# A change to a kernel

A Trainium2 kernel in raw Bass. Each change is traced through the code before it is run; then its result is given, and at the end why.

## The inputs

From the reference program:

~~~python
kernel_name = 'mk_seq_postln_d4_jaxref_r8_ce08e7'
~~~

The reference program's inputs, by name, type and shape:

~~~text
L0_attn_x: float32 [4, 1024, 128]
L0_attn_W_in: float32 [128, 128]
L0_attn_W_router: float32 [4, 128]
L0_attn_W_kv: float32 [256, 128]
L0_attn_W_beta: float32 [128, 128]
L0_attn_b_beta: float32 [4, 32]
L0_attn_W_q: float32 [32, 128]
L0_attn_W_out: float32 [128, 32]
L0_ffn_cn_w1: float32 [128, 128]
L0_ffn_cn_b1: float32 [128]
L0_ffn_cn_w2: float32 [128, 64]
L0_ffn_cn_b2: float32 [64]
L0_ffn_cn_w3: float32 [64, 32]
L0_ffn_cn_b3: float32 [32]
L0_ffn_cn_w4: float32 [32, 1]
L0_ffn_cn_b4: float32 [1]
L0_ffn_gc_w1: float32 [128, 64]
L0_ffn_gc_b1: float32 [64]
L0_ffn_gc_w2: float32 [64, 32]
L0_ffn_gc_b2: float32 [32]
L0_ffn_gc_w3: float32 [32, 1]
L0_ffn_gc_b3: float32 [1]
L0_ffn_adaptive_range: float32 [1]
L1_attn_pre_norm_w: float32 [128]
L1_attn_conv_w: float32 [128, 1, 4]
L1_attn_conv_b: float32 [128]
L1_attn_w_a: float32 [128, 128]
L1_attn_w_i: float32 [128, 128]
L1_attn_w_v: float32 [128, 128]
L1_attn_out_proj_w: float32 [128, 128]
L1_attn_decay_bias: float32 [128]
L1_attn_ffn_norm_w: float32 [128]
L1_attn_w_gate_up: float32 [1024, 128]
L1_attn_w_down: float32 [128, 512]
L1_ffn_weights: float32 [128, 128]
L1_ffn_scale: float32 [128]
L1_ffn_bias: float32 [128]
L2_attn_W_in: float32 [128, 136]
L2_attn_b_in: float32 [136]
L2_attn_W_g: float32 [136, 8]
L2_attn_b_g: float32 [8]
L2_attn_W_out: float32 [136, 128]
L2_attn_b_out: float32 [128]
L2_ffn_w_gate: float32 [352, 128]
L2_ffn_w_up: float32 [352, 128]
L2_ffn_w_down: float32 [128, 352]
L3_attn_ln1_w: float32 [2, 128]
L3_attn_ln2_w: float32 [2, 128]
L3_attn_x_maa: float32 [2, 128]
L3_attn_w_maa: float32 [2, 128]
L3_attn_k_maa: float32 [2, 128]
L3_attn_v_maa: float32 [2, 128]
L3_attn_r_maa: float32 [2, 128]
L3_attn_g_maa: float32 [2, 128]
L3_attn_tm_w1: float32 [2, 128, 160]
L3_attn_tm_w2: float32 [2, 5, 32, 128]
L3_attn_td_w1: float32 [2, 128, 64]
L3_attn_td_w2: float32 [2, 64, 128]
L3_attn_time_decay: float32 [2, 2, 64]
L3_attn_time_first: float32 [2, 2, 64]
L3_attn_Wr: float32 [2, 128, 128]
L3_attn_Wk: float32 [2, 128, 128]
L3_attn_Wv: float32 [2, 128, 128]
L3_attn_Wo: float32 [2, 128, 128]
L3_attn_Wg: float32 [2, 128, 128]
L3_attn_gn_w: float32 [2, 128]
L3_attn_gn_b: float32 [2, 128]
L3_attn_ck_maa: float32 [2, 128]
L3_attn_cr_maa: float32 [2, 128]
L3_attn_cWk: float32 [2, 128, 384]
L3_attn_cWv: float32 [2, 384, 128]
L3_attn_cWr: float32 [2, 128, 128]
L3_attn_ln_out_w: float32 [128]
L3_ffn_Wqkv: float32 [6, 128, 3072]
L3_ffn_q_scale: float32 [6, 64]
L3_ffn_k_scale: float32 [6, 64]
L3_ffn_Wo: float32 [6, 1024, 128]
L3_ffn_ln_g: float32 [6, 128]
L3_ffn_ln_b: float32 [6, 128]
L3_ffn_W1: float32 [6, 128, 682]
L3_ffn_b1: float32 [6, 682]
L3_ffn_W2: float32 [6, 341, 128]
L3_ffn_b2: float32 [6, 128]
~~~

## The kernel

This version passes the check below. Parts that the changes do not touch are left out, as marked.

~~~python
from contextlib import ExitStack
import numpy as np
import concourse.bass as bass
import concourse.mybir as mybir
F32 = mybir.dt.float32
U32 = mybir.dt.uint32
ALU = mybir.AluOpType
ACT = mybir.ActivationFunctionType
AX = mybir.AxisListType.X
P = 128
BATCH, SEQ = 4, 1024
TOK = BATCH * SEQ
# ... lines 13 to 22 left out
class Engine:
    def __init__(self, name, eng, sems, known, found):
        self.name, self.eng, self.sems, self.known, self.found = name, eng, sems, known, found
        self.layer, self.n, self.loops = None, 0, {}
    def enter(self, layer, bias=0):
        self.layer, self.n = layer, bias
# ... lines 29 to 41 left out
    def loaded(self, label=None):
        self.n += 15
        return self.did(label)[0], 16
    def last(self):
        return self._value(self.layer, self.name, tuple(self.loops), self.n, 0, None)
    def after(self, *label, back=0, of=None, layer=None):
        key = (layer or self.layer, *label)
        if self.known is None:
            return self.sems[layer or self.layer, self.name], 1
        return self._value(*self.known.at[key], back, of)
    def _value(self, layer, name, loops, n, back, of):
# ... lines 53 to 55 left out
        if back:
            of = of or loops[-1]
            n -= back * self.known.per[layer, name, of][0]
# ... lines 59 to 67 left out
    def turns(self, loop, count, also=()):
# ... lines 69 to 94 left out
STEPS = 32
# ... lines 96 to 102 left out
LAYERS = ["cells", "coupling", "recurrence", "binary", "scan", "fp4", "rwkv", "entry", "local", "exit"]
# ... lines 104 to 182 left out
class Core:
    def __init__(self, nc, ctx, ins, out, places, known, found, layers):
# ... lines 185 to 187 left out
        self.sems.update({(a, e): ctx.enter_context(nc.semaphore(f"{a}_{e}_landed"))
                          for a in ("entry", "local", "exit") for e in STREAMS})
# ... lines 190 to 198 left out
        self.dram = ins
# ... lines 200 to 213 left out
    def w(self, layer, name, a=0, n=None):
# ... lines 215 to 217 left out
    def fill(self, e, ring, implied=False):
# ... lines 219 to 224 left out
        elif ring.per_turn is not None:
            e.eng.wait_ge(*e.after("drained", ring.name, ring.phase, k - n + ring.per_turn, back=1))
# ... lines 227 to 238 left out
    def norm_pe(self, e, tag, src, sq, ready, centre=True, mean="mean"):
        if centre:
            for t in range(TILES):
                e.eng.wait_ge(*e.after(*ready, t))
                self.product(e, self.to_dve, [(self.c(mean), src[:, tok(t)])])
# ... lines 244 to 246 left out
    def norm_act(self, e, tag, src, sq, ready, eps, centre=True):
        for t in range(TILES):
# ... lines 249 to 252 left out
            self.nc.scalar.activation(sq[:, tok(t)], src[:, tok(t)], ACT.Square).then_inc(*e.did((tag, "squares", t)))
# ... lines 254 to 262 left out
    def norm_dve(self, e, tag, src, sq, dst, ready, scale=None, centre=True):
        if centre:
            for t in range(TILES):
                e.eng.wait_ge(*e.after(*ready, t))
                bank, label = self.drain(e, self.to_dve)
                self.nc.vector.tensor_tensor(src[:, tok(t)], src[:, tok(t)], bank, ALU.subtract).then_inc(
                    *e.did(label))
                e.found.at[(e.layer, tag, "centred", t)] = e.found.at[(e.layer, *label)]
        for t in range(TILES):
            e.eng.wait_ge(*e.after(tag, "rstd", t))
            if scale is None:
                self.nc.vector.tensor_tensor(dst[:, tok(t)], src[:, tok(t)], sq[:, tok(t)], ALU.mult).then_inc(
                    *e.did((tag, "x", t)))
            else:
                self.nc.vector.scalar_tensor_tensor(dst[:, tok(t)], src[:, tok(t)], scale, sq[:, tok(t)],
# ... lines 278 to 280 left out
    def begin(self, e, layer, bias=0):
        before = "setup" if layer == self.layers[0] else self.layers[self.layers.index(layer) - 1]
# ... lines 283 to 294 left out
    st = core.b[7]
# ... lines 296 to 308 left out
def cells_tensor(core, e):
# ... lines 310 to 357 left out
    with e.turns("time", SEQ // STEPS):
        for s in range(STEPS):
            at = lambda x, h: x[:, h * HALF:(h + 1) * HALF]
            pe.wait_ge(*(e.after("kS", s - 1) if s else e.after("kS", STEPS - 1, back=1)))
# ... lines 362 to 364 left out
            for h in range(PARTS):
                pe.wait_ge(*(e.after("kT", s - 1, h) if s else e.after("kT", STEPS - 1, h, back=1)))
# ... lines 367 to 369 left out
            if s > 0:
                pe.wait_ge(*e.after("S", s - 1, PARTS - 1))
                if s == 1:
                    pe.wait_ge(*e.after("qd_c"))
                    pe.wait_ge(*e.after("out", back=1))
                nc.tensor.matmul(out_bank[:, (s - 1) * 4:s * 4], u["S"][s % 2], u["qd_c"][:, (s - 1) * 4:s * 4],
                                 start=True, stop=True, skip_group_check=True).then_inc(*e.did(("Sq", s - 1)))
            if s + 1 < STEPS:
                if s >= 1:
                    pe.wait_ge(*e.after("outer", s - 1, PARTS - 1))
                else:
                    pe.wait_ge(*e.after("outer", STEPS - 1, PARTS - 1, back=1))
                if (s + 1) % 4 == 0:
                    pe.wait_ge(*e.after("xrep", (s + 1) // 4, back=1))
                values(s + 1, ("v", s + 1))
            g, m = (s // 4 - 1) % G, s % 4
            if m == 0:
                pe.wait_ge(*e.after("xrep", g, back=int(s < 4)))
                pe.wait_ge(*e.after("beta", (g - 2) % G, back=int(s < 8)))
# ... lines 389 to 411 left out
def cells_scalar(core, e):
# ... lines 413 to 430 left out
    def repeat_x(g, start, label, turn=None):
        src = u["xp"][:, start:start + TOK].rearrange("p (b t) -> p t b", b=BATCH)
        src = src[:, 0:4, :] if turn is None else src[:, bass.ds(turn * STEPS, 4), :]
        nc.scalar.activation(u["xrep"][:, 4 * g:4 * g + 4, :].rearrange("p s (b j) -> p s b j", b=BATCH),
                             src.unsqueeze(3).broadcast_to([P, 4, BATCH, 32]), ACT.Copy).then_inc(*e.did(label))
# ... lines 436 to 442 left out
    with e.turns("time", SEQ // STEPS) as turn:
        for s in range(STEPS):
# ... lines 445 to 453 left out
            if s % 4 == 0:
                g = (s // 4 - 2) % G
                act.wait_ge(*e.after("bS", 4 * g + 3, back=int(s < 8)))
                act.wait_ge(*e.after("logits", g, back=int(s < 4)))
# ... lines 458 to 467 left out
def cells_vector(core, e):
# ... lines 469 to 494 left out
    for h in range(2):
        bank, label = core.drain(e, core.to_dve)
        qd = u["qd"][:, 0:TOK].rearrange("p (t b) -> p t b", b=BATCH)[:, h * TILE:(h + 1) * TILE, :]
        tt(qd, bank.unsqueeze(2).broadcast_to([P, TILE, BATCH]),
           core.c("own_seq").unsqueeze(1).broadcast_to([P, TILE, BATCH]), ALU.mult).then_inc(*e.did(label))
# ... lines 500 to 522 left out
    tt(lg, lg, row[0].unsqueeze(1).broadcast_to([P, BLK, SEQ]), ALU.subtract).then_inc(*e.did("lmax"))
# ... lines 524 to 539 left out
    tt(wt, wt, row[0].unsqueeze(1).broadcast_to([P, BLK, SEQ]), ALU.mult).then_inc(*e.did())
# ... lines 541 to 548 left out
    tt(wt, wt, row[1].unsqueeze(1).broadcast_to([P, BLK, SEQ]), ALU.mult).then_inc(*e.did())
# ... lines 550 to 557 left out
    def spread(v, s, h):
        return v[:, NB * h:NB * h + NB, s].unsqueeze(2).broadcast_to([P, NB, NST])
    cut = lambda a, h: a[:, h * HALF:(h + 1) * HALF].rearrange("p (n i) -> p n i", n=NB)
    with e.turns("time", SEQ // STEPS) as turn:
# ... lines 562 to 565 left out
        dve.wait_ge(*e.after("aS", STEPS - 1, back=1))
# ... lines 567 to 571 left out
        dve.wait_ge(*e.after("Sq", STEPS - 1, back=1))
        nc.vector.tensor_scalar(u["qd_c"], u["qd"][:, bass.ds(turn * (STEPS * BATCH), STEPS * BATCH)], 1.0, None,
                                ALU.mult).then_inc(*e.did("qd_c"))
        for s in range(STEPS):
# ... lines 576 to 588 left out
            for h in range(PARTS):
# ... lines 590 to 592 left out
                elif s == 0:
                    dve.wait_ge(*e.after("Sq", STEPS - 2, back=1))
# ... lines 595 to 630 left out
def cells_pool(core, e):
# ... lines 632 to 636 left out
    with e.turns("time", SEQ // STEPS) as turn:
        for s in range(STEPS):
            S = u["S"][s % 2]
            for h in range(PARTS):
                pool.wait_ge(*(e.after("S", s - 1, h) if s else e.after("S", STEPS - 1, h, back=1)))
            if s % 4 == 0:
                pool.wait_ge(*e.after("beta", s // 4, back=int(s // 4 < G - 2)))
            nc.gpsimd.tensor_tensor(u["bS"], S, u["beta"][:, s, :], ALU.mult).then_inc(*e.did(("bS", s)))
            by = lambda v: v[:, :, s].unsqueeze(2).broadcast_to([P, BLK, NST])
# ... lines 646 to 699 left out
def coupling_vector(core, e):
# ... lines 701 to 714 left out
    for c in range(CYCLES):
        src = b[5] if c else core.x
        for t in range(TILES):
# ... lines 718 to 724 left out
            nc.vector.tensor_tensor(b[5][:, tok(t)], b[4][:, tok(t)], src[:, tok(t)], ALU.add).then_inc(
# ... lines 726 to 793 left out
def recurrence_vector(core, e):
# ... lines 795 to 843 left out
    for s in range(BATCH):
# ... lines 845 to 864 left out
        tt(chunks(b[0], s), chunks(b[0], s), sm[:, 64:64 + n].unsqueeze(2).broadcast_to([P, n, CHUNK]),
# ... lines 866 to 978 left out
def round_fp4(core, e, tag, mag, sign, out, other, n, weights_of_sign=True):
# ... lines 980 to 983 left out
    scale, inverse = sm[:, 0:k], sm[:, 1024:1024 + k]
    blocks = lambda a: a.rearrange("p (k i) -> p k i", i=QBLK)
    spread = lambda a: a.unsqueeze(2).broadcast_to([P, k, QBLK])
# ... lines 987 to 991 left out
    nc.vector.reciprocal(inverse, scale).then_inc(*e.did())
    chain()
    tt(blocks(mag), blocks(mag), spread(inverse), ALU.mult).then_inc(*e.did())
# ... lines 995 to 1159 left out
RL, HS, WC = 2, 64, 16
# ... lines 1161 to 1179 left out
def rwkv_tensor(core, e):
# ... lines 1181 to 1184 left out
    for r in range(RL):
# ... lines 1186 to 1202 left out
        for d in range(WC):
            for t in range(TILES):
                pe.wait_ge(*e.after(f"{r}pair", d, t))
                n = (TILE // WC) * (WC - d)
                src = b[7][:, tok(t)] if d == 0 else b[7][:, tok(t)].rearrange("p (c s) -> p c s", s=WC)[:, :, d:WC]
                core.product(e, core.to_dve, [(core.c("block64"), src)], cols=n)
# ... lines 1209 to 1250 left out
def rwkv_scalar(core, e):
# ... lines 1252 to 1256 left out
    for r in range(RL):
# ... lines 1258 to 1295 left out
        for s in range(BATCH):
            for j in range(8):
# ... lines 1298 to 1301 left out
                nc.scalar.activation(m, bank[:, P:2 * P].unsqueeze(1).broadcast_to([P, PER_TILE, P]),
# ... lines 1303 to 1306 left out
                for half in range(2):
                    bank, label = core.drain(e, core.to_act)
                    src = bank.rearrange("p (c v) -> p c v", v=P)
                    dst = b[6 + s % 2][:, (j * 8 + half * 4) * HS:(j * 8 + half * 4 + 4) * HS].rearrange(
                        "p (c v) -> p c v", v=HS)
                    nc.scalar.activation(dst[0:64], src[0:64, :, 0:64], ACT.Copy).then_inc(*e.did())
                    nc.scalar.activation(dst[64:P], src[64:P, :, 64:P], ACT.Copy).then_inc(*e.did(label))
# ... lines 1314 to 1327 left out
def rwkv_vector(core, e):
# ... lines 1329 to 1345 left out
    for r in range(RL):
# ... lines 1347 to 1411 left out
        for s in range(BATCH):
            cs = C[:, seq(s)].rearrange("p (c s) -> p c s", s=WC)
            tt(T[:, seq(s)].rearrange("p (c s) -> p c s", s=WC), cs,
               cs[:, :, WC - 1:WC].broadcast_to([P, CH_SEQ, WC]), ALU.subtract).then_inc(*e.did((f"{r}toend", s)))
            alias((f"{r}pair_done", s), (f"{r}toend", s))
        nc.vector.tensor_copy(core.small2[:, 0:RCH].unsqueeze(2), ends).then_inc(*e.did(f"{r}ends"))
# ... lines 1418 to 1423 left out
        def masked(s, j):
            m = sm[:, (j % 2) * 1024:(j % 2 + 1) * 1024].rearrange("p (c v) -> p c v", c=PER_TILE)
            dve.wait_ge(*e.after(f"{r}vcopy", s, j))
            tt(m, m, core.c("own_chunk").unsqueeze(2).broadcast_to([P, PER_TILE, P]), ALU.mult).then_inc(
# ... lines 1428 to 1505 left out
DEPTH, HEADS, HEAD, WIN = 6, 16, 64, 32
GROUPS = HEADS // 4
SUBS = TILE // P
HALVES = SEQ // TILE
QUARTERS, QTOK = 4, SEQ // 4
# ... lines 1511 to 1515 left out
STREAMS = ("moved", "xs", "xs2", "wk", "wq", "vo", "ffn", "keys_out", "keys_in", "queries_out", "queries_in",
# ... lines 1517 to 1535 left out
def local_layout(i):
    out = {"qk": [], "vo": [], "ffn": [], "scale": []}
    n = HEADS * HEAD
    for d in range(DEPTH):
        g = lambda k: i["L3_ffn_" + k][d]
        qkv = g("Wqkv")
        units = lambda a: a.reshape(P, GROUPS, 4, 2, 32).transpose(0, 1, 3, 2, 4).reshape(P, -1)
# ... lines 1543 to 1556 left out
class Work:
# ... lines 1558 to 1562 left out
    def fill(self, e, *name):
# ... lines 1564 to 1566 left out
        if e.known is not None:
# ... lines 1568 to 1570 left out
            elif e.loops:
                again = max(m for m in range(len(order)) if m % n == k % n)
                e.eng.wait_ge(*e.after("freed", *order[again], back=1))
        return self.banks[k % n]
def local_buffers(core):
    b = core.b
    cut = lambda a, at, n: a[:, at:at + n]
    units = lambda a, n: a.rearrange("p (g u t) -> p g u t", u=2, t=n)
    even = core.wbuf[0]
    return dict(
        Z=b[8], Q=[units(cut(b[1], n * 2048, 2048), QTOK) for n in range(2)],
        K=[units(cut(a, 0, 2304), WIN + QTOK) for a in (b[2], b[0])],
        norms=cut(b[3], 0, 2048).rearrange("p (n g t) -> p n g t", n=2, t=QTOK),
        vo=cut(b[3], 2048, 2048).rearrange("p (r c) -> p r c", r=4),
        table=[cut(b[4], n * SEQ, SEQ) for n in range(4)],
        prob=[cut(b[5], n * 1024, 1024).rearrange("p (c k) -> p c k", c=HEADS) for n in range(2)],
        probT=[cut(b[5], (2 + n) * 1024, 1024).rearrange("p (c w q) -> p c w q", c=HEADS, w=2) for n in range(2)],
        slots=[cut(b[6], n * TILE, TILE) for n in range(8)] + [cut(b[7], n * TILE, TILE) for n in range(4)],
        wk=cut(b[7], 2048, 1024), wq=cut(b[7], 3072, 1024),
        m=[cut(a, 2304, 1024) for a in (b[2], b[0])] + [cut(core.small, n * 1024, 1024) for n in range(2)],
        sq=[cut(a, 3328, TILE) for a in (b[2], b[0])] + [cut(even, 3584 + n * TILE, TILE) for n in range(2)],
        xs=cut(core.x, 0, SEQ), xs2=cut(core.x, SEQ, SEQ),
        fsq=[cut(core.x, 2 * SEQ + n * TILE, TILE) for n in range(2)],
        normed=[cut(core.x, 3 * SEQ + n * TILE, TILE) for n in range(2)],
        gelu=[cut(even, n * TILE, TILE) for n in range(3)], gated=[cut(even, 1536 + n * TILE, TILE) for n in range(3)],
        inverse=[cut(even, 3072 + n * QTOK, QTOK) for n in range(2)], attention=cut(b[2], 3840, QTOK),
        top=[cut(core.heads, 32 * n, 16) for n in range(2)], total=[cut(core.heads, 32 * n + 16, 16) for n in range(2)],
        scales=cut(core.heads, 64, 42), scale=cut(core.heads, 106, 6),
        pairs=[cut(b[6], n * 2048, 2048) for n in range(2)], folded=[cut(b[1], 2048, 2048), cut(b[5], 0, 2048)],
        score_banks=core.bank[3:5], value_banks=core.bank[5:7], out_bank=core.bank[7],
    )
NAMES = ("K", "Q")
def earlier(f):
    return (f - 1, {}) if f else (QUARTERS - 1, {"back": 1})
def ffn_w(core, name, a=0, n=None):
    at, m, rows = core.w_at["ffn"][name]
    return core.wbuf[1][0:rows, at + a:at + (m if n is None else a + n)]
def shifted_load(sp, dst, Z, start, n, first):
    skip = 1 if first else 0
    top = sp.dma_start(dst[0:64, :], Z[0:64, bass.ds(start, n)])
    low = sp.dma_start(dst[64:P, skip:n], Z[64:P, bass.ds(start - 1 + skip, n - skip)])
    return top, low
def entry_sync(core, e):
    sp, u, d_ = e.eng, local_buffers(core), core.dram
    for sem, n in e.everything(core.layers[core.layers.index("entry") - 1] if core.layers[0] != "entry" else "setup"):
        sp.wait_ge(sem, n)
    e.enter("entry")
    st = core.streams(e)
    for s in st.values():
        s.enter("entry")
    sp.dma_start(u["Z"][:, :], core.x[:, :]).then_inc(*st["moved"].loaded())
    sp.dma_start(d_["kept"], core.x[:, :]).then_inc(*st["moved"].loaded("moved"))
    sp.dma_start(core.heads[:, 64:106], d_["scale"]).then_inc(*e.loaded("weights"))
    sp.dma_start(core.b[4][:, :], d_["tables"]).then_inc(*st["ffn"].loaded("tables"))
    sp.dma_start(u["wk"], d_["qk"][0:P, 0:1024]).then_inc(*st["wk"].loaded("wk"))
    sp.dma_start(u["wq"], d_["qk"][0:P, 1024:2048]).then_inc(*st["wq"].loaded("wq"))
    for d in range(2):
        sp.dma_start(u["pairs"][d], d_["pairs"][d * P:d * P + P, :]).then_inc(*st[f"pair{d}"].loaded(("pair", d)))
    sp.wait_ge(*st["moved"].after("moved"))
    for q in range(2):
        top, low = shifted_load(sp, u["xs"][:, q * QTOK:(q + 1) * QTOK], u["Z"], q * QTOK, QTOK, q == 0)
        top.then_inc(*st["xs"].loaded())
        low.then_inc(*st["xs"].loaded("xs" if q else None))
    for name, n in (("K", 0), ("Q", 1)):
        norms_out_in(core, st, sp, e, name, 3)
    for d in range(DEPTH):
        sp.wait_ge(*e.after("folded", d, "scalar"))
        sp.wait_ge(*e.after("folded", d, "vector"))
        sp.dma_start(d_["vo"][d * P:d * P + P, :], u["folded"][d % 2]).then_inc(*st[f"fold{d % 2}"].loaded(("stored", d)))
        if d + 2 < DEPTH:
            sp.dma_start(u["pairs"][d % 2], d_["pairs"][(d + 2) * P:(d + 3) * P, :]).then_inc(
                *st[f"pair{d % 2}"].loaded(("pair", d + 2)))
    sp.wait_ge(*st["fold0"].after("stored", DEPTH - 2))
    sp.wait_ge(*st["fold1"].after("stored", DEPTH - 1))
    sp.dma_start(core.b[3][:, 2048:4096], d_["vo"][0:P, :]).then_inc(*st["vo"].loaded("vo"))
    for s in st.values():
        s.leave()
    e.leave()
def hold(core, e, sem, value):
    e.eng.wait_ge(sem, value)
    if e.loops:
        e.eng.sem_inc(core.sems["setup", "sync_steps"], 1)
def norms_out_in(core, st, sp, e, name, f):
    u, n = local_buffers(core), NAMES.index(name)
    kind = ("keys", "queries")[n]
# ... lines 1656 to 1671 stand in the diff
        sp.wait_ge(sem, n)
    e.enter("local", bias=4096)
    e.eng.sem_inc(*e.did("weights"))
    st = core.streams(e)
    for s in st.values():
        s.enter("local", bias=4096)
    with e.turns("turn", TURNS, also=st.values()) as turn:
        for f in range(QUARTERS):
            slot = (f + 2) % 4
# ... lines 1681 to 1686 stand in the diff
            low.then_inc(*st["xs"].loaded(("xs", f)))
            norms_out_in(core, st, sp, e, "K", f)
            row = bass.ds(((turn + 1) // BATCH) * P, P)
            if f == 2:
                hold(core, e, *e.after("filled", f, "K", 3))
                sp.dma_start(u["wk"], d_["qk"][row, 0:1024]).then_inc(*st["wk"].loaded("wk"))
            norms_out_in(core, st, sp, e, "Q", f)
            if f == 2:
                hold(core, e, *e.after("filled", f, "Q", 3))
                sp.dma_start(u["wq"], d_["qk"][row, 1024:2048]).then_inc(*st["wq"].loaded("wq"))
            if f == 0:
                hold(core, e, *e.after("added", 0))
                hold(core, e, *e.after("ffn_added", 1, back=1))
                top, low = shifted_load(sp, u["xs2"], u["Z"], ((turn + 3) % BATCH) * SEQ, SEQ, True)
                top.then_inc(*st["xs2"].loaded())
                low.then_inc(*st["xs2"].loaded("xs2"))
                width = core.wsize["ffn"]
                sp.dma_start(core.wbuf[1][:, 0:width], d_["ffn"][bass.ds(((turn + 3) // BATCH) * P, P), :]).then_inc(
                    *st["ffn"].loaded("ffn"))
            if f == 3:
                hold(core, e, *e.after("value", 3, 1, 3))
                vrow = bass.ds((((turn + 1) % TURNS) // BATCH) * P, P)
                sp.dma_start(core.b[3][:, 2048:4096], d_["vo"][vrow, :]).then_inc(*st["vo"].loaded("vo"))
    for s in st.values():
        s.leave()
    e.leave()
def exit_sync(core, e):
    sp, u, d_ = e.eng, local_buffers(core), core.dram
    for sem, n in e.everything("local"):
        sp.wait_ge(sem, n)
    e.enter("exit")
    st = core.streams(e)
    for s in st.values():
        s.enter("exit")
    sp.dma_start(core.wbuf[1][:, 0:core.wsize["ffn"]], d_["ffn"][DEPTH * P:(DEPTH + 1) * P, :]).then_inc(
        *e.loaded("weights"))
    sp.dma_start(core.b[4][:, :], d_["kept"]).then_inc(*st["moved"].loaded("kept"))
    sp.wait_ge(*e.after("added", 0))
    top, low = shifted_load(sp, u["xs2"], u["Z"], (BATCH - 1) * SEQ, SEQ, True)
    top.then_inc(*st["xs2"].loaded())
    low.then_inc(*st["xs2"].loaded("xs2"))
    for s in st.values():
        s.leave()
    e.leave()
class LocalTensor:
    def __init__(self, core, e):
        self.core, self.e, self.nc, self.pe, self.u = core, e, core.nc, e.eng, local_buffers(core)
        core.work.filled = 0
    def project(self, f, name, g):
        e, pe, u, a = self.e, self.pe, self.u, (f + 1) % QUARTERS
        if g == 0 and e.layer == "local":
            if name == "K":
                pf, kw = earlier(f)
                pe.wait_ge(*e.after("xs", pf, **kw))
            if f == 3:
                pe.wait_ge(*e.after("w" + name.lower()))
        elif g == 0:
            pe.wait_ge(*e.after("xs"))
            pe.wait_ge(*e.after("cleared"))
            pe.wait_ge(*e.after("w" + name.lower()))
        bank = self.core.work.fill(e, f, name, g)
        for n in range(2):
            mm = self.nc.tensor.matmul(bank[:, n * QTOK:(n + 1) * QTOK], u["w" + name.lower()][:, (2 * g + n) * P:(2 * g + n + 1) * P],
                                       u["xs"][:, a * QTOK:(a + 1) * QTOK], start=True, stop=True)
        mm.then_inc(*e.did(("filled", f, name, g)))
    def sums(self, f, name):
        e, pe, u = self.e, self.pe, self.u
        bank = self.core.work.fill(e, f, name, "sums")
        pe.wait_ge(*e.after("squares", f, name, GROUPS - 1))
        for n in range(2):
            for g in range(GROUPS):
                mm = self.nc.tensor.matmul(bank[32 * g:32 * g + 32, 0:QTOK], self.core.c("spread"),
                                           u["sq"][g][:, n * QTOK:(n + 1) * QTOK], start=n == 0, stop=n == 1,
                                           skip_group_check=True)
        mm.then_inc(*e.did(("filled", f, name, "sums")))
    def score_masks(self, f, jj):
        e, pe, u, nc, core = self.e, self.pe, self.u, self.nc, self.core
        pf, kw = earlier(f)
        if jj == 0:
            pe.wait_ge(*e.after("scaled", pf, "Q", GROUPS - 1, **kw))
        pe.wait_ge(*(e.after("lowered", f, 0) if jj else e.after("lowered", pf, 1, **kw)))
        n = SUBS * 2 * WIN
        lo = P + (n if f == 0 and jj == 0 else 0)
        for bank in u["score_banks"]:
            nc.tensor.matmul(bank.rearrange("p (g k) -> p g k", g=2), core.half[:, 0:P],
                             core.half[:, lo:lo + n].unsqueeze(1).broadcast_to([P, 2, n]), start=True, stop=False,
# ... lines 1773 to 1790 left out
    def value(self, f, jj, win):
        e, pe, u = self.e, self.pe, self.u
        if f == 0 and jj == 0 and win == 0:
            pe.wait_ge(*e.after("vo", back=1))
# ... lines 1795 to 1799 left out
        else:
            pf, kw = earlier(f)
            pe.wait_ge(*e.after("kept", pf, 1, win + 2, **kw))
        bank = u["value_banks"][win % 2]
        for c in range(4):
            mm = self.nc.tensor.matmul(bank[32 * c:32 * c + 32, :], u["xs"][:, at:at + WIN], u["vo"][:, c],
                                       start=True, stop=True)
        mm.then_inc(*e.did(("value", f, jj, win)))
    def attend(self, q, jj):
        e, pe, u = self.e, self.pe, self.u
        if e.layer == "local":
            kw = {"back": 1} if jj and q == QUARTERS - 1 else {}
            pe.wait_ge(*e.after("turned", q, jj, **kw))
            pe.wait_ge(*e.after("kept", q, jj, 3, **kw))
            if jj == 0:
                pe.wait_ge(*e.after("added", q))
        terms = [(n, g) for n in range(2) for g in range(GROUPS)]
# ... lines 1817 to 1826 left out
    def turn_back(self, f):
# ... lines 1828 to 1832 left out
        mm.then_inc(*e.did(("back", f)))
    def mean(self, h):
        e, pe = self.e, self.pe
        bank = self.core.work.fill(e, "mean", h)
        if h == 0:
            pe.wait_ge(*e.after("xs2"))
            if e.layer == "local":
                pe.wait_ge(*e.after("cleared", back=1))
# ... lines 1841 to 1865 left out
def entry_tensor(core, e):
    core.begin(e, "entry")
    t, u = LocalTensor(core, e), local_buffers(core)
    for name in NAMES:
        for g in range(GROUPS):
            t.project(3, name, g)
        t.sums(3, name)
    for d in range(DEPTH):
        e.eng.wait_ge(*e.after("pair", d))
        for c in range(4):
            if d:
                e.eng.wait_ge(*e.after("fold", d - 1, c))
            for g in range(GROUPS):
# ... lines 1879 to 1884 left out
def entry_scalar(core, e):
# ... lines 1886 to 1888 left out
    for name in NAMES:
        for g in range(GROUPS):
            a.square(3, name, g)
        a.inverse(3, name)
# ... lines 1893 to 1901 left out
def entry_vector(core, e):
# ... lines 1903 to 1916 left out
    nc.vector.memset(u["xs"][64:P, 0:1], 0.0).then_inc(*e.did())
# ... lines 1918 to 1920 left out
    for name in NAMES:
        for g in range(GROUPS):
# ... lines 1923 to 1933 left out
def entry_pool(core, e):
    core.begin(e, "entry")
    p = LocalPool(core, e)
    for name in NAMES:
        for g in range(GROUPS):
            p.add(3, name, g)
    p.keep_last(3)
    for name in NAMES:
        for g in range(GROUPS):
            p.scale(3, name, g)
    e.leave()
def local_tensor(core, e):
    core.begin(e, "local", bias=4096)
# ... lines 1947 to 1992 left out
class LocalScalar:
    def __init__(self, core, e):
        self.core, self.e, self.nc, self.act, self.u = core, e, core.nc, e.eng, local_buffers(core)
    def square(self, f, name, g):
# ... lines 1997 to 2000 left out
        elif e.layer == "local":
            pf, kw = earlier(f)
            act.wait_ge(*e.after("filled", pf, "Q", "sums", **kw))
        self.nc.scalar.activation(u["sq"][g], self.core.work.place(e, f, name, g), ACT.Square).then_inc(
            *e.did(("squares", f, name, g)))
    def inverse(self, f, name):
        e, act, n = self.e, self.act, NAMES.index(name)
        r = self.u["inverse"][n]
# ... lines 2009 to 2011 left out
        self.nc.scalar.activation(r, r, ACT.Exp, scale=-0.5).then_inc(*e.did(("inverse", f, name)))
# ... lines 2013 to 2027 left out
    def attention(self, f):
        e, act, u = self.e, self.act, self.u
        act.wait_ge(*e.after("attended", (f - 1) % QUARTERS, 1))
        if e.layer == "local":
            pf, kw = earlier(f)
            act.wait_ge(*e.after("back", pf, **kw))
# ... lines 2034 to 2044 left out
                                  bias=self.core.c("eps5")).then_inc(*e.did(("freed", "variance", h)))
        act.wait_ge(*e.last())
        self.nc.scalar.activation(self.u["fsq"][h], self.u["fsq"][h], ACT.Exp, scale=-0.5).then_inc(
            *e.did(("frstd", h)))
    def gelus(self, h, ks):
        e, act = self.e, self.act
        self.nc.scalar.preload_act_table(ACT.Gelu)
        for k in ks:
            n = IC[k][1]
            act.wait_ge(*e.after("filled", "gate", h, k))
            if e.layer == "local" and h == 0:
                act.wait_ge(*e.after("gated", 1, k, back=1))
            elif h:
                act.wait_ge(*e.after("gated", 0, k))
            self.nc.scalar.activation(self.u["gelu"][k][0:n], self.core.work.place(e, "gate", h, k)[0:n], ACT.Gelu,
                                      bias=ffn_w(self.core, "b1gate", k, 1)[0:n]).then_inc(*e.did(("freed", "gate", h, k)))
        self.nc.scalar.preload_act_table_set(LN_EXP)
def local_scalar(core, e):
    core.begin(e, "local", bias=4096)
    a = LocalScalar(core, e)
    core.nc.scalar.preload_act_table_set(LN_EXP)
    with e.turns("turn", TURNS):
        for f in range(QUARTERS):
            for g in range(GROUPS):
                a.square(f, "K", g)
            a.keep_value(f, 0, 0)
            a.keep_value(f, 0, 1)
            a.square(f, "Q", 0)
            a.attention(f)
            a.inverse(f, "K")
            if f == 1:
                a.ffn_squares(0)
                a.ffn_squares(1)
            for g in range(1, GROUPS):
                a.square(f, "Q", g)
            a.keep_value(f, 0, 2)
            a.keep_value(f, 0, 3)
            a.inverse(f, "Q")
            if f == 1:
                a.ffn_inverse(0)
                a.ffn_inverse(1)
            if f == 3:
                for win in range(4):
                    a.keep_value(f, 1, win)
            a.exps(f, 0)
            if f >= 2:
                a.gelus(f - 2, range(1))
            if f < 3:
                for win in range(4):
                    a.keep_value(f, 1, win)
            if f >= 2:
                a.gelus(f - 2, range(1, 3))
            a.exps(f, 1)
    e.leave()
class LocalVector:
    def __init__(self, core, e):
        self.core, self.e, self.nc, self.dve, self.u = core, e, core.nc, e.eng, local_buffers(core)
    def chain(self):
        self.dve.wait_ge(*self.e.last())
    def rope(self, f, name, g):
        e, dve, u, n = self.e, self.dve, self.u, NAMES.index(name)
        p, a, bank = 4 * n + g, (f + 1) % QUARTERS, self.core.work.place(e, f, name, g)
        m, stt = u["m"][p % 4], self.nc.vector.scalar_tensor_tensor
        dve.wait_ge(*e.after("squares", f, name, g))
        if name == "Q":
            dve.wait_ge(*e.after("turned_pair", f, "K", g))
        elif e.layer == "local":
            pf, kw = earlier(f)
            dve.wait_ge(*e.after("turned_pair", pf, "Q", g, **kw))
        at = slice(a * QTOK, (a + 1) * QTOK)
        cos, sin = u["table"][2 - 2 * n][:, at], u["table"][3 - 2 * n][:, at]
        s = u["scale"][:, 3 - 3 * n:6 - 3 * n]
        x = [bank[:, 0:QTOK], bank[:, QTOK:2 * QTOK]]
        part = lambda k: m[:, k * QTOK:(k + 1) * QTOK]
        stt(part(0), x[0], s[:, 0:1], cos, ALU.mult, ALU.mult).then_inc(*e.did())
        stt(part(1), x[1], s[:, 1:2], cos, ALU.mult, ALU.mult).then_inc(*e.did())
        stt(part(2), x[1], s[:, 2:3], sin, ALU.mult, ALU.mult).then_inc(*e.did())
        stt(part(3), x[0], s[:, 0:1], sin, ALU.mult, ALU.mult).then_inc(*e.did(("freed", f, name, g)))
    def guard(self, f, name):
        e, dve, n = self.e, self.dve, NAMES.index(name)
# ... lines 2125 to 2131 stand in the diff
    def lower(self, f, jj):
        e, dve, u = self.e, self.dve, self.u
        top, prob = u["top"][jj], u["prob"][jj]
        dve.wait_ge(*e.after("scored", f, jj))
        banks = [bank.rearrange("p (h k) -> p h k", h=8) for bank in u["score_banks"]]
        for b, bank in enumerate(banks):
            self.nc.vector.tensor_reduce(top[:, 8 * b:8 * b + 8], bank, AX, ALU.max).then_inc(*e.did())
        self.chain()
        for b, bank in enumerate(banks):
            self.nc.vector.tensor_tensor(prob[:, 8 * b:8 * b + 8, :], bank,
                                         top[:, 8 * b:8 * b + 8].unsqueeze(2).broadcast_to([P, 8, 2 * WIN]),
                                         ALU.subtract).then_inc(*e.did())
        e.name_last("lowered", f, jj)
    def normalise(self, f, jj):
        e, dve, u = self.e, self.dve, self.u
        p, total = u["prob"][jj], u["total"][jj]
        dve.wait_ge(*e.after("exp", f, jj))
        self.nc.vector.tensor_reduce(total, p, AX, ALU.add).then_inc(*e.did())
        self.chain()
        self.nc.vector.reciprocal(total, total).then_inc(*e.did())
        self.chain()
        self.nc.vector.tensor_tensor(p, p, total.unsqueeze(2).broadcast_to([P, HEADS, 2 * WIN]), ALU.mult).then_inc(
            *e.did())
        self.chain()
        if jj:
            dve.wait_ge(*e.after("attended", (f - 1) % QUARTERS, 1))
        else:
            pf, kw = earlier(f)
            dve.wait_ge(*e.after("attended", pf, 0, **kw))
        self.nc.vector.transpose(u["probT"][jj].rearrange("p c w q -> p (c w q)").bitcast(U32),
                                 p.rearrange("p c k -> p (c k)").bitcast(U32)).then_inc(*e.did(("turned", f, jj)))
    def add(self, f, start):
        e, dve, u = self.e, self.dve, self.u
        dve.wait_ge(*e.after("back", f))
        dve.wait_ge(*e.last())
        y = u["Z"][:, bass.ds(start, QTOK)]
        self.nc.vector.tensor_tensor(y, y, u["out_bank"][:, 2 * P:4 * P], ALU.add).then_inc(*e.did(("added", f)))
    def centre(self, h):
        e, dve = self.e, self.dve
        xf = self.u["xs2"][:, tok(h)]
        dve.wait_ge(*e.after("filled", "mean", h))
        self.nc.vector.tensor_tensor(xf, xf, self.core.work.place(e, "mean", h), ALU.subtract).then_inc(
            *e.did(("freed", "mean", h)))
        e.name_last("centred", h)
    def norm(self, h):
        e, dve, n = self.e, self.dve, self.u["normed"][h]
        dve.wait_ge(*e.after("frstd", h))
        if e.layer == "local":
            dve.wait_ge(*e.after("ffn"))
            dve.wait_ge(*e.after("filled", "a", h, 2, back=1))
        self.nc.vector.scalar_tensor_tensor(n, self.u["xs2"][:, tok(h)], ffn_w(self.core, "ln_g"), self.u["fsq"][h], ALU.mult,
                                            ALU.mult).then_inc(*e.did())
        self.chain()
        self.nc.vector.tensor_scalar(n, n, ffn_w(self.core, "ln_b"), None, ALU.add).then_inc(*e.did(("normed", h)))
        if h:
            self.nc.vector.memset(self.u["xs2"][64:P, 0:1], 0.0).then_inc(*e.did("cleared"))
    def gate(self, h, k):
        e, dve, n = self.e, self.dve, IC[k][1]
        dve.wait_ge(*e.after("freed", "gate", h, k))
        dve.wait_ge(*e.after("filled", "a", h, k))
        if h:
            dve.wait_ge(*e.after("filled", "down", 0))
        elif e.layer == "local":
            dve.wait_ge(*e.after("filled", "down", 1, back=1))
        self.nc.vector.scalar_tensor_tensor(self.u["gated"][k][0:n], self.core.work.place(e, "a", h, k)[0:n],
                                            ffn_w(self.core, "b1a", k, 1)[0:n], self.u["gelu"][k][0:n], ALU.add,
                                            ALU.mult).then_inc(*e.did(("freed", "a", h, k)))
        e.name_last("gated", h, k)
    def ffn_add(self, h, start):
        e, dve = self.e, self.dve
        dve.wait_ge(*e.after("filled", "down", h))
        dve.wait_ge(*e.last())
        y = self.u["Z"][:, bass.ds(start + h * TILE, TILE)]
        self.nc.vector.scalar_tensor_tensor(y, self.core.work.place(e, "down", h), ffn_w(self.core, "b2"), y, ALU.add,
                                            ALU.add).then_inc(*e.did(("freed", "down", h)))
        e.name_last("ffn_added", h)
def local_vector(core, e):
    core.begin(e, "local", bias=4096)
    v = LocalVector(core, e)
    with e.turns("turn", TURNS) as turn:
        old = ((turn + 3) % BATCH) * SEQ
        for f in range(QUARTERS):
# ... lines 2214 to 2218 left out
            for name in NAMES:
                for g in range(GROUPS):
# ... lines 2221 to 2223 left out
            v.add(f, (turn % BATCH) * SEQ + (f - 1) * QTOK if f else old + 3 * QTOK)
# ... lines 2225 to 2242 left out
class LocalPool:
    def __init__(self, core, e):
        self.core, self.e, self.nc, self.pool, self.u = core, e, core.nc, e.eng, local_buffers(core)
# ... lines 2246 to 2248 left out
    def add(self, f, name, g):
# ... lines 2250 to 2252 left out
        if g == 0 and e.layer == "local":
            pf, kw = earlier(f)
            pool.wait_ge(*e.after("scored", pf, 1, **kw))
        dst = self.tokens(f, name)[:, g]
        cos, sin = (m[:, k * 2 * QTOK:(k + 1) * 2 * QTOK].rearrange("p (u t) -> p u t", u=2) for k in range(2))
        self.nc.gpsimd.tensor_tensor(dst, cos, sin, ALU.add).then_inc(
            *e.did(("turned_pair", f, name, g)))
    def scale(self, f, name, g):
        e, pool, u, n = self.e, self.pool, self.u, NAMES.index(name)
        if g == 0:
            pool.wait_ge(*e.after(("keys", "queries")[n] + "_in", f))
            pool.wait_ge(*e.last())
        x = self.tokens(f, name)[:, g]
        self.nc.gpsimd.tensor_tensor(x, x, u["norms"][:, n, g].unsqueeze(1).broadcast_to([P, 2, QTOK]), ALU.mult).then_inc(
            *e.did(("scaled", f, name, g)))
    def keep_last(self, f):
# ... lines 2269 to 2273 left out
        if e.layer == "local":
            pool.wait_ge(*e.after("scored", f, 0))
        norms = u["norms"][:, 0, :, QTOK - WIN:].unsqueeze(2).broadcast_to([P, GROUPS, 2, WIN])
        self.nc.gpsimd.tensor_tensor(u["K"][(a + 1) % 2][:, :, :, 0:WIN], u["K"][a % 2][:, :, :, QTOK:], norms,
                                     ALU.mult).then_inc(*e.did(("before", f)))
def local_pool(core, e):
    core.begin(e, "local", bias=4096)
    p = LocalPool(core, e)
    with e.turns("turn", TURNS):
        for f in range(QUARTERS):
            for name in NAMES:
                for g in range(GROUPS):
                    p.add(f, name, g)
            p.keep_last(f)
            for name in NAMES:
                for g in range(GROUPS):
# ... lines 2290 to 2322 left out
def exit_vector(core, e):
# ... lines 2324 to 2326 left out
    v.add(0, start + 3 * QTOK)
# ... lines 2328 to 2344 left out
PROGRAMS = {
# ... lines 2346 to 2353 left out
    "local": (local_tensor, local_scalar, local_vector, local_pool),
    "exit": (exit_tensor, exit_scalar, exit_vector, idle_pool("exit")),
}
SYNC = {"entry": entry_sync, "local": local_sync, "exit": exit_sync}
def program(nc, x, const, dram, weights, out, places, known, found, layers):
    with ExitStack() as ctx:
        core = Core(nc, ctx, dram, out, places, known, found, layers)
# ... lines 2361 to 2371 left out
        def _(sp):
            e = engine("sync", sp)
            e.enter("setup")
            sp.dma_start(core.x[:], x).then_inc(*e.loaded())
            sp.dma_start(core.const[:], const).then_inc(*e.loaded("weights"))
            e.leave()
            for k, layer in enumerate(layers):
# ... lines 2379 to 2386 left out
                sp.dma_start(core.wbuf[LAYERS.index(layer) % 2][:, 0:n], weights[layer]).then_inc(
                    *e.loaded("weights"))
# ... lines 2389 to 2415 left out
def run_layers(inputs, layers, bacc, launch):
    i = {k: np.asarray(v) for k, v in inputs.items()}
    layers = [a for k in layers for a in (("entry", "local", "exit") if k == "local" and "entry" not in layers else (k,))]
    w = layouts(i)
    local = local_layout(i)
    stacked = lambda name: np.concatenate([pack(d) for d in local[name]])
    arrays = {"x": np.ascontiguousarray(i["L0_attn_x"].reshape(TOK, P).T),
              "const": pack(constants()), "tables": pack(local_shapes()[0]),
              "qk": stacked("qk"), "pairs": stacked("vo"), "ffn": stacked("ffn"),
              "scale": np.concatenate([pack(d) for d in local["scale"]], axis=1),
              **{"w_" + k: pack(w[k]) for k in layers if k not in SYNC}}
    places = {k: columns(v) for k, v in w.items()}
    places["ffn"] = columns(local["ffn"][0])
    def make():
        nc = bacc.Bacc("TRN2", target_bir_lowering=False, num_devices=1)
        ap = {n: nc.dram_tensor(n, a.shape, F32, kind="ExternalInput").ap() for n, a in arrays.items()}
        for n, shape in (("kept", (P, TOK)), ("vo", (DEPTH * P, 4 * TILE)), ("norms", (32, QTOK))):
            ap[n] = nc.dram_tensor(n, shape, F32, kind="Internal").ap()
        out = nc.dram_tensor("out", (P, TOK), F32, kind="ExternalOutput").ap()
# ... lines 2435 to 2438 left out
~~~

## The check

Each version is built for the chip and then run in the instruction-level simulator with its race detector on. The run must end, and the outputs must be finite and agree with the reference within bounds. A version can fail by a data race, a semaphore race, a deadlock, NaN or inf, wrong values, a read of memory that it has not written, or a refusal by the build. The simulator fills memory that was never written with NaN and refuses most reads of bytes that still belong to an earlier tile.

## Change 1, to the kernel above

~~~diff
--- before.py
+++ after.py
@@ -1656,16 +1656,11 @@
     pf, kw = earlier(f)
     hold(core, e, *e.after("inverse", f, name))
     if e.layer == "local":
-        hold(core, e, *e.after(kind + "_in", pf, **kw))
-    scratch = core.dram["norms"][16 * n:16 * n + 16, :]
-    sp.dma_start(scratch, u["inverse"][n][0:P:8, :]).then_inc(*st[kind + "_out"].loaded((kind + "_out", f)))
-    hold(core, e, *st[kind + "_out"].after(kind + "_out", f))
-    if e.layer == "local":
         hold(core, e, *e.after("scaled", pf, name, GROUPS - 1, **kw))
-    for r in range(4):
-        src = scratch.rearrange("(g r) t -> r g t", r=4)[r].unsqueeze(0).broadcast_to([32, GROUPS, QTOK])
-        sp.dma_start(u["norms"][32 * r:32 * r + 32, n], src).then_inc(
-            *st[kind + "_in"].loaded((kind + "_in", f) if r == 3 else None))
+    for g in range(GROUPS):
+        for m in range(4):
+            sp.dma_start(u["norms"][m:P:4, n, g], u["inverse"][n][32 * g:32 * g + 32, :]).then_inc(
+                *st[kind + "_in"].loaded((kind + "_in", f) if (g, m) == (3, 3) else None))
 def local_sync(core, e):
     sp, u, d_ = e.eng, local_buffers(core), core.dram
     for sem, n in e.everything("entry"):
@@ -1681,6 +1676,10 @@
             if f == 2:
                 hold(core, e, *e.after("ffn_added", 1, back=1))
             hold(core, e, *e.after("value", slot, 1, 3, **({"back": 1} if f < 2 else {})))
+            if f:
+                hold(core, e, *st["xs"].after("xs", f - 1))
+            else:
+                hold(core, e, *st["xs"].after("xs", 3, back=1))
             start = ((turn if f < 2 else turn + 1) % BATCH) * SEQ + slot * QTOK
             top, low = shifted_load(sp, u["xs"][:, slot * QTOK:(slot + 1) * QTOK], u["Z"], start, QTOK, slot == 0)
             top.then_inc(*st["xs"].loaded())
@@ -2125,7 +2124,7 @@
         dve.wait_ge(*e.after("filled", f, name, "sums"))
         if e.layer == "local":
             pf, kw = earlier(f)
-            dve.wait_ge(*e.after(("keys", "queries")[n] + "_out", pf, **kw))
+            dve.wait_ge(*e.after(("keys", "queries")[n] + "_in", pf, **kw))
         self.nc.vector.tensor_scalar(self.u["inverse"][n], self.core.work.place(e, f, name, "sums")[:, 0:QTOK], 1e-24, None,
                                      ALU.max).then_inc(*e.did(("freed", f, name, "sums")))
         e.name_last("guarded", f, name)
~~~

### Trace

1. Hunks in order.
- `norms_out_in`: drops the hold on `kind + "_in"` of the earlier quarter, the `scratch` DRAM copy and the hold on `kind + "_out"`. Four broadcast loads become 16 SBUF-to-SBUF DMAs from `u["inverse"][n][32g:32g+32, :]` to `u["norms"][m:P:4, n, g]`, all on stream `kind_in`.
- `local_sync`: adds a hold on stream `xs`, label `("xs", f-1)`, or `("xs", 3)` with back=1 at f=0.
- `guard`: the DVE wait moves from `_out` to `_in` of the earlier quarter.

2. Shapes. `norms` is `[P, 2, 4, 256]` in `b[3]` columns 0:2048. `[m:P:4, n, g]` gives 32 partitions by 256. The source has 32 partitions by 256. Both are fp32 SBUF. The Trainium skill's DMA page takes the partition from dim 0, and the step of 4 is in dim 0. The old code already stepped dim 0 by 8 on the source side. The operand is legal.

3. Is the mapping the same? In the old code, scratch row 4g+r is inverse row 32g+8r, and it goes to partitions 32r..32r+31 of group g. In the new code, partition p=m+4i gets row 32g+i, so p=32r+j gets row 32g+8r+j//4.
- p=0: row 32g, same as before.
- p=31: row 32g+7, formerly 32g.
- p=32: row 32g+8, same. p=127: row 32g+31, formerly 32g+24.
The result is equal when the eight rows 8r..8r+7 of a group are equal. They come from `sums`, where `self.core.c("spread")` fills all 32 rows of each group from four heads. The constant's values are left out. Its 32-column output, its name and the old pick of every eighth row are consistent with eight copies per head. The printed lines show no inequality.

4. Coverage. For each g, m=0..3 covers residues 0..3 mod 4, so all 128 partitions are written once and no two of the 16 DMAs overlap. No byte of `norms[:, n]` is left unwritten.

5. Counts. Each DMA adds 16, so a batch adds 256 and the label sits on (3,3), the last. A waiter on that label needs all 256 of the batch. The skill warns about two DMAs in flight sharing a semaphore, where a later one fills an earlier one's count. Here no wait names an intermediate value, so only the full sum matters. Per turn `keys_in` rises by 4*256=1024, formerly 256, below the bias of 4096, so a back=1 value on the first turn stays non-negative. Over about 24 turns the rise is about 24,600 if the count is never taken down; the lines of `turns` are left out.

6. Can batch f increments mix with batch f-1, now that the `_in` hold is gone? Sync still holds `("scaled", pf, name, GROUPS - 1)`. Pool's `scale` at g=0 waits on `_in` of its quarter before any scaling. So `scaled` of pf implies that all 256 increments of pf arrived. At f=0 the pair is (3, back=1), and for a middle quarter it is f=1 after f=0. The hold orders the write over the earlier write as well as over Pool's reads. `keep_last(f)` also reads `norms[:, 0]`, and `local_pool` issues it before `scale` K of the same f, whose g=0 has a wait on `e.last()`. Covered.

7. Write-after-read on `inverse[n]`. DVE's `guard(f)` overwrites it, and the readers are now the `_in` DMAs of pf. The wait names `_in` of pf, so all 16 reads are finished. ScalarE's `inverse` writes the same tile later, after the guard. At local's first turn the back=1 wait is already met; the entry's readers were waited by the entry's Pool `scale` of K and Q before Pool left that layer, and sync starts local after `everything("entry")`. The wait lines of `begin` are left out, but entry Pool's dependence on `_in` is as strong as before.

8. Is the DVE wait itself raced by new increments? Batch f is issued after hold `("inverse", f, name)`, which needs `guard(f)`, which follows DVE's wait for batch f-1. The wait always precedes the next increments.

9. Does the stronger guard close a cycle? `guard(f, K)` needs `_in(f-1, K)`, which needs `scaled(f-2, K, 3)` and `inverse(f-1, K)`. Pool's `scale(f-2)` needs its adds, `_in(f-2)` and `scored(f-2, 0)` through `keep_last`. PE scores of f-1 wait on `scaled(f-2, Q, 3)`, and DVE's `lower(f-1, ·)` waits on those scores. The exact DVE order is partly left out, but everything needed belongs to quarters before f, ahead of the guard. Sync's own queue before `_in(f-1, K)` has the same value hold that stood before `_out(f-1, K)`. The chain always descends in quarter.

10. The new `xs` hold. It waits for a DMA pair sync issued itself one quarter earlier, which needs no engine, so it cannot deadlock. The two DMAs give 32 per quarter, 128 per turn. At f=0 of turn 0 the value is the bias, the same one PE uses with `e.after("xs", 3, back=1)` in `project`. Stream `after` inside the loop was already used by the `_out` hold, and `also=st.values()` gives the streams their loop. At f=2 it waits on `("xs", 1)`, issued earlier that turn. It makes the `xs` increments of one quarter complete before the next, replacing any order that the removed DMA holds supplied.

11. Names left without a writer. `keys_out` and `queries_out` stay in `STREAMS` but load nothing. `moved` and the pair streams already load nothing in local. The one printed wait on an `_out` label was in `guard` and has moved. The `norms` DRAM tensor is declared and unused. `kind` is still used.

12. The removed `_out` hold also paced `sync_steps`. Per call, holds in local fall from four to two and one is added per quarter, so its total falls. No printed line waits on a fixed count of it.

13. Weighing. No race, cycle or unwritten read follows from the printed lines. The riskiest access is the 16-DMA write into `norms` straight from `inverse`. The `scaled` hold closes its destination, and the `_in` wait in `guard` closes its source. The remaining doubts are the contents of `spread` (wrong values if not eight equal copies) and how the left-out `turns` carries a per-turn count of 1024. The forecast is a pass.

Verdict before the run: it passes the check (chance of passing: 82 in 100).

### Result

The version passed the check. It also gave the right result on a Trainium2 chip.

## Why change 1 passed

A near version failed with a semaphore race:

~~~text
SemaphoreRace: SP (I-393) increments semaphore 171:local_xs_landed from 4160 to 4176 and is not ordered after PE (I-7933)'s wait for it >= 4160, which can be met by SP (I-321) (incremented it to 4144), SP (I-328) (incremented it to 4160) and also by SP (I-328) (incremented it to 4160) and this update: on hardware the wait may pass after either.
~~~

From that version to this one:

~~~diff
--- before.py
+++ after.py
@@ -1677,4 +1677,8 @@
                 hold(core, e, *e.after("ffn_added", 1, back=1))
             hold(core, e, *e.after("value", slot, 1, 3, **({"back": 1} if f < 2 else {})))
+            if f:
+                hold(core, e, *st["xs"].after("xs", f - 1))
+            else:
+                hold(core, e, *st["xs"].after("xs", 3, back=1))
             start = ((turn if f < 2 else turn + 1) % BATCH) * SEQ + slot * QTOK
             top, low = shifted_load(sp, u["xs"][:, slot * QTOK:(slot + 1) * QTOK], u["Z"], start, QTOK, slot == 0)
~~~

The easiest place to break was the `xs` semaphore. The removed `_out` transfer and its hold had made sync wait, each quarter, for a DMA issued after that quarter's `xs` pair. That likely ordered the pairs in the passing kernel: both sides of each DMA split over 16 engines, and the Trainium skill's DMA page says an engine's semaphore write lands after all its earlier writes.

With local's bias of 4096 and 32 per quarter, f=0 ends at 4128 and f=1 at 4160. The near version's message names SP (I-321) to 4144 and SP (I-328) to 4160, then SP (I-393) to 4176: likely the f=2 top load. PE (I-7933) waits for 4160, likely `e.after("xs", pf, **kw)` in `project` at f=2. I-393's increment could stand in for a missing one of the f=1 pair.

The two versions differ only in `hold(core, e, *st["xs"].after("xs", f - 1))` and its back=1 form at f=0. They make sync see the previous pair whole before issuing another. The deciding rule behind the message: an increment that a wait does not count, but that could stand in for one that it counts, must be ordered after that wait or after the increments that it counts. The same DMA page warns of it for two DMAs sharing a semaphore. For `_in`, `scaled` of the earlier quarter does the same job.

The trace in hindsight. The forecast was right. Step 10 decided it: the new hold "makes the `xs` increments of one quarter complete before the next", and its 32 per quarter and 128 per turn recount correctly. Step 6 closed the same risk for `_in`. Step 11 is false in "The one printed wait on an `_out` label was in `guard`": the kernel before the change had a second, `hold(core, e, *st[kind + "_out"].after(kind + "_out", f))`, which this change removed.
Step 3 rested on the left-out contents of `spread`, step 5 on the left-out `turns`, step 7 partly on `begin`, and step 9 partly on DVE order; step 6 needs left-out lines of `keep_last`. The check and the correct chip result settle the doubts about `spread` and the count of 1024 for these inputs.

To carry over. When a change removes a DMA and the wait on its completion, check every other DMA stream from the same queue: its consecutive batches may have been ordered only by that wait. If so, where consecutive batches share a semaphore and a wait names the count of one batch, each batch's increments must again come after the waits on the previous batch or after that batch's increments, for example by a hold on the previous batch's full count before the next is issued.
